# A change to a kernel

A Trainium2 kernel in raw Bass. Each change is traced through the code before it is run; then its result is given, and at the end why.

## The inputs

From the reference program:

~~~python
kernel_name = 'mk_decoder_preln_d2_seqx_r8_5e5c4a'
~~~

The reference program's inputs, by name, type and shape:

~~~text
x: float32 [4, 256, 256]
ctx_512: float32 [4, 256, 64]
L0_attn_q_w: float32 [2048, 256]
L0_attn_q_b: float32 [2048]
L0_attn_k_w: float32 [2048, 256]
L0_attn_k_b: float32 [2048]
L0_attn_v_w: float32 [2048, 256]
L0_attn_v_b: float32 [2048]
L0_attn_a_w: float32 [16, 256]
L0_attn_a_b: float32 [16]
L0_attn_b_w: float32 [16, 256]
L0_attn_b_b: float32 [16]
L0_attn_og_w: float32 [2048, 256]
L0_attn_o_w: float32 [256, 2048]
L0_attn_o_b: float32 [256]
L0_xattn_W_k: float32 [64, 64]
L0_xattn_b_k: float32 [64]
L0_xattn_ln_gamma: float32 [256]
L0_xattn_ln_beta: float32 [256]
L0_ffn_U: float32 [8, 256, 64]
L0_ffn_V: float32 [8, 64, 256]
L0_ffn_W1: float32 [256, 256]
L0_ffn_b1: float32 [256]
L0_ffn_W2: float32 [256, 8]
L0_ffn_b2: float32 [8]
L1_attn_Wqkv_w: float32 [768, 256]
L1_attn_Wqkv_b: float32 [768]
L1_attn_out_w: float32 [256, 256]
L1_attn_out_b: float32 [256]
L1_xattn_Wq: float32 [2048, 256]
L1_xattn_w_kc_q: float32 [16, 128, 192]
L1_xattn_w_kc_kv: float32 [16, 128, 64]
L1_xattn_W_qr: float32 [16, 192, 64]
L1_xattn_W_kr: float32 [16, 64, 64]
L1_xattn_Wo: float32 [256, 2048]
L1_ffn_w_gate: float32 [256, 8]
L1_ffn_w_gate_up: float32 [8, 256, 256]
L1_ffn_w_down: float32 [8, 128, 256]
L1_ffn_w_sh_gate_up: float32 [256, 1024]
L1_ffn_w_sh_down: float32 [512, 256]
~~~

## The kernel

This version passes the check below. Parts that the changes do not touch are left out, as marked.

~~~python
from contextlib import ExitStack, contextmanager
import concourse.bass as bass
from concourse import mybir
F32 = mybir.dt.float32
F32R = mybir.dt.float32r
ALU = mybir.AluOpType
ACT = mybir.ActivationFunctionType
AX_X = mybir.AxisListType.X
ds = bass.ds
P = 128
B, S, D = 4, 256, 256
T = B * S
NT = T // P
KT = D // P
# ... lines 15 to 25 left out
PAIRS = H1 // 2
ALL = PAIRS * B
OUT_AT = 5
BEHIND = 3
RING = 8
# ... lines 31 to 34 left out
CHUNKS = 2 * HP2
STEPS = 2 * CHUNKS
NQ = 32
BLOCKS = Q2 // NQ
TILES = 2 * Q2 // P
# ... lines 40 to 42 left out
E6, I6, SH6 = 8, 128, 512
SF = SH6 // P
UNITS = E6 + SF
# ... lines 46 to 61 left out
def ln_before(s, b):
    return B + WOVEN.index((s, b)) if s in (1, 2, 3) else B * s + b
class Chain:
    def __init__(self, eng, sem):
        self.eng, self.sem, self.n, self.loop = eng, sem, 0, None
    def value(self):
        if self.loop is None:
            return self.n
        i, first, start, per = self.loop
# ... lines 71 to 114 left out
        "a_w": tiles(g["L1_attn_Wqkv_w"].T),
# ... lines 116 to 158 left out
def decoder(nc, a, out):
    with ExitStack() as kept:
        def sb(name, shape, dt=F32):
            return kept.enter_context(nc.sbuf_tensor(name, shape, dt))
        def passing(stack, name, shape, dt=F32):
            return stack.enter_context(nc.sbuf_tensor(name, shape, dt))
        def sem(name):
            return kept.enter_context(nc.semaphore(name))
        bank = [kept.enter_context(nc.psum_tensor(f"bank{n}", [P, 512], F32)) for n in range(8)]
        X = sb("X", [P, NT, D])
        HN = sb("HN", [P, NT, D])
        HT = sb("HT", [P, KT, T])
# ... lines 171 to 179 left out
        with ExitStack() as at_end:
            passing(at_end, "big_first_half", [P, 8192])
            down_hi, down_lo = [passing(at_end, n, [P, E6, D], F32R) for n in ("down_hi", "down_lo")]
# ... lines 183 to 189 left out
        work = sb("work", [P, 9216])
        with ExitStack() as late:
            passing(late, "o_w_first_half", [P, H0 // 2, D])
            lat_hi, lat_lo = passing(late, "lat_hi", [P, T], F32R), passing(late, "lat_lo", [P, T], F32R)
        o_w = sb("o_w", [P, H0, D])
        with ExitStack() as late:
            x_lo = passing(late, "x_lo", [P, KT, T], F32R)
# ... lines 197 to 237 left out
        latT = sb("latT", [P, T])
# ... lines 239 to 270 left out
        wq = big[:, 12288:12288 + H2 * D].rearrange("p (h i) -> p h i", h=H2)
        wkc = work[:, 5376:5376 + H2 * Q2].rearrange("p (h q) -> p h q", h=H2)
        A = big[:, 0:HP2 * KT * 2 * Q2].rearrange("p (m k c) -> p m k c", m=HP2, k=KT)
        a_b = sb("a_b", [P, 6])
        a_bs = sb("a_bs", [P, 6])
        a_par = sb("a_par", [P, 2])
        aob_row = sb("aob_row", [P, D])
        a_q = work[:, 0:1024].rearrange("p (j m t) -> p j m t", j=2, m=KT)
        a_k = [work[:, 1024:2048].rearrange("p (o m t) -> p o m t", o=2, m=KT),
               o_w[:, H0 // 2:H0 // 2 + 4, :].rearrange("p (o m) t -> p o m t", o=2)]
        a_vT = work[:, 2048:2560].rearrange("p (m t) -> p m t", m=KT)
# ... lines 282 to 284 left out
        a_p = work[:, 4672:4672 + RING * TB * S].rearrange("p (n t s) -> p n t s", n=RING, t=TB)
        a_cT = HN[:, TB:2 * TB, :]
        a_pT = big[:, 8192:12288].rearrange("p (n l t) -> p n l t", n=8, l=TB)
        a_nm = sb("a_nm", [P, RING, TB])
        a_sum = sb("a_sum", [P, RING, TB])
        a_rc = sb("a_rc", [P, RING, TB])
        AS = [b[:, :].rearrange("p (t s) -> p t s", t=TB) for b in (bank[2], bank[3], bank[0], bank[6])]
# ... lines 292 to 297 stand in the diff
        l_rot = work[:, 3072:4608].rearrange("p (o t) -> p o t", o=TILES)
        l_p = work[:, 4608:6656].rearrange("p (n t l) -> p n t l", n=4, t=TB)
        l_pT = work[:, 6656:8704].rearrange("p (n j l t) -> p n j l t", n=2, j=2, l=TB)
        l_cT = big[:, 8192:16384].rearrange("p (m t) -> p m t", m=HP2)
# ... lines 302 to 304 left out
        LQ = bank[0:2]
# ... lines 306 to 311 left out
        e_gate = sb("e_gate", [P, KT, E6])
        e_rev = sb("e_rev", [P, E6])
        e_gu = big[:, 0:4096].rearrange("p (k e f) -> p k e f", k=KT, e=E6)
        e_sgu = big[:, 4096:6144].rearrange("p (k f) -> p k f", k=KT)
        e_dn = big[:, 6144:8192].rearrange("p (e d) -> p e d", e=E6)
        e_r = work[:, 8704:8704 + 6 * NT * E6].rearrange("p (n t e) -> p n t e", n=6, t=NT)
# ... lines 318 to 325 left out
        EL = bank[2][:, 0:NT * E6].rearrange("p (t e) -> p t e", t=NT)
        with ExitStack() as early:
            H_hi, H_lo = passing(early, "H_hi", [P, KT, T], F32R), passing(early, "H_lo", [P, KT, T], F32R)
            W_hi, W_lo = [passing(early, n, [P, 2, KT, 4 * D0], F32R) for n in ("W_hi", "W_lo")]
        with ExitStack() as last:
            E_hi = passing(last, "E_hi", [P, KT, T], F32R)
            passing(last, "Gw_end", [P, 1024])
            US_hi = passing(last, "US_hi", [P, KT, 2, SH6], F32R)
        Gw = sb("Gw", [P, HP2, TILES, P])
        with ExitStack() as mid:
            f_wvu = passing(mid, "f_wvu", [P, 2048])
            gam_row = passing(mid, "gam_row", [P, S])
            bet_row = passing(mid, "bet_row", [P, S])
            f_w1 = passing(mid, "f_w1", [P, KT, D])
            f_sel = passing(mid, "f_sel", [FK, FM, P])
            a_ow = passing(mid, "a_ow", [P, KT, D])
            a_w = passing(mid, "a_w", [P, KT, 3 * D])
        f_v = f_wvu[:, 0:1024].rearrange("p (k c) -> p k c", k=KT)
# ... lines 344 to 349 stand in the diff
        shared_hi = sb("shared_hi", [P, SF, D], F32R)
        def unit_part(u, of_experts, of_shared):
            if u < SF:
                return of_shared[:, :, :, u * P:u * P + P]
            return of_experts[:, :, u - SF]
        def unit_weights(u):
            if u < SF:
# ... lines 357 to 363 stand in the diff
        ld_w = sem("ld_w")
        ld_first = [sem(f"ld_first{n}") for n in range(2)]
        ld_b = [sem(f"ld_b{j}") for j in range(2)]
        h_hi = sem("h_hi")
# ... lines 368 to 375 left out
        ln_h = sem("ln_h")
        ln_tr = sem("ln_tr")
        ln_ht = sem("ln_ht")
# ... lines 379 to 411 left out
        ld_6 = sem("ld_6")
# ... lines 413 to 442 left out
        fo_read = sem("fo_read")
# ... lines 444 to 455 left out
        at_od = sem("at_od")
        as_rc = sem("as_rc")
        ap_ok = sem("ap_ok")
        ac_mm = sem("ac_mm")
# ... lines 460 to 464 left out
        xl_ok = sem("xl_ok")
        ah_ok = sem("ah_ok")
        al_ok = sem("al_ok")
        lb_mm = sem("lb_mm")
        lb_rot = sem("lb_rot")
        lb_add = sem("lb_add")
        lat_r = sem("lat_r")
# ... lines 472 to 494 left out
        eg_ok = sem("eg_ok")
# ... lines 496 to 499 left out
        d_hi = sem("d_hi")
        d_lo = sem("d_lo")
# ... lines 502 to 509 left out
        def _(sp):
# ... lines 511 to 520 left out
            for dst, src in ((ctxT, "ctxT"), (wk_T[:, :], "wk_T"), (bk_col[:, :], "bk")):
                sp.dma_start(dst, a[src]).then_inc(ld_cx, 16)
# ... lines 523 to 534 left out
            for dst, src in ((ctx_tok, "ctx"), (cos_k, "cos_k"), (sin_k, "sin_k")):
                sp.dma_start(dst, a[src]).then_inc(ld_k, 16)
            sp.wait_ge(pj_mm, NT * H0)
            for dst, src in ((gam_row, "gam"), (bet_row, "bet")):
                sp.dma_start(dst[:, :], a[src].partition_broadcast(P)).then_inc(ld_2, 16)
            for dst, src in ((f_w1[:], "f_w1"), (f_b1[:], "f_b1"), (f_w2[:], "f_w2"), (f_sel[:], "f_sel"), (f_v, "f_v"), (f_u, "f_u")):
                sp.dma_start(dst, a[src]).then_inc(ld_3, 16)
            sp.dma_start(f_b2[:, :], a["f_b2"].partition_broadcast(P)).then_inc(ld_3, 16)
            for dst, src in ((a_w, "a_w"), (a_b, "a_b"), (a_par, "a_par"), (a_ow, "a_ow"), (e_gate, "e_gate")):
                sp.dma_start(dst[:], a[src]).then_inc(ld_4, 16)
            for dst, src in ((aob_row, "aob"), (e_rev, "e_rev")):
                sp.dma_start(dst[:, :], a[src].partition_broadcast(P)).then_inc(ld_4, 16)
# ... lines 547 to 550 left out
            for dst, src in ((qr_T, "qr_T"), (kr_T, "kr_T")):
                sp.dma_start(dst, a[src]).then_inc(ld_g, 16)
            sp.dma_start(wq, a["wq"]).then_inc(ld_a, 16)
            for dst, src in ((kc_kv, "kc_kv"), (wo_T, "wo_T")):
                sp.dma_start(dst, a[src]).then_inc(ld_p, 16)
# ... lines 556 to 561 left out
            sp.wait_ge(lb_rot, TILES * CHUNKS)
            sp.dma_start(e_dn, a["e_dn"]).then_inc(ld_6, 16)
            for b in range(B):
                sp.wait_ge(ey_ok, E6 * b + E6)
# ... lines 566 to 568 left out
        def _(pool):
            nc.gpsimd.memset(half[:, :], -0.5).then_inc(consts, 1)
            pool.wait_ge(consts, 1)
            def ln_power(s, b, place=None):
                at = TB * b if place is None else place
                pool.wait_ge(ln_ve, ln_before(s, b) + 1)
                nc.gpsimd.tensor_tensor(ln_r[:, at:at + TB], ln_var[:, at:at + TB], half[:, 0:TB],
                                        ALU.pow).then_inc(ln_pw, 1)
            def weights_lo(h, j, src):
                pool.wait_ge(w_hi, h + 1)
                nc.gpsimd.tensor_tensor(W_lo[:, j].rearrange("p k c -> p (k c)"), src,
                                        W_hi[:, j].bitcast(F32).rearrange("p k c -> p (k c)"), ALU.subtract).then_inc(w_lo, 1)
# ... lines 581 to 594 left out
            pool.wait_ge(ln_h, B)
# ... lines 596 to 626 left out
            pool.wait_ge(fo_read, B)
            nc.gpsimd.memset(work[:, 2560:4672], 0.0).then_inc(consts, 1)
            pool.wait_ge(ln_h, 4 * B)
            pool.wait_ge(ld_4, 16 * 7)
            nc.gpsimd.tensor_tensor(X[:, :, :], X[:, :, :], aob_row[:, :].unsqueeze(1).broadcast_to([P, NT, D]),
                                    ALU.add).then_inc(x_bias, 1)
            def normalise(K):
                pool.wait_ge(as_rc, K + 1)
                for n in (2 * K, 2 * K + 1):
                    nc.gpsimd.tensor_tensor(a_p[:, n % RING], a_p[:, n % RING],
                                            a_rc[:, n % RING, :].unsqueeze(2).broadcast_to([P, TB, S]), ALU.mult).then_inc(ap_ok, 1)
            def latent_input_lo(b):
                pool.wait_ge(xh_ok, b + 1)
                pool.wait_ge(ln_ht, ln_before(4, b) + 1)
                cols = slice(b * S, b * S + S)
                nc.gpsimd.tensor_tensor(x_lo[:, :, cols], HT[:, :, cols], x_hi[:, :, cols].bitcast(F32), ALU.subtract).then_inc(xl_ok, 1)
            def fused_lo(p, k):
                pool.wait_ge(ah_ok, KT * p + k + 1)
                nc.gpsimd.tensor_tensor(A_lo[:, p % 2, k, :], A[:, p, k, :], A_hi[:, p % 2, k, :].bitcast(F32), ALU.subtract).then_inc(al_ok, 1)
            for K in range(ALL):
                b, k = divmod(K, PAIRS)
                if b and k == OUT_AT:
                    ln_power(4, b - 1, 0)
                normalise(K)
                if b > 1 and k == 0:
                    latent_input_lo(b - 2)
# ... lines 653 to 662 stand in the diff
                for j in range(2):
                    n = (2 * s + j) % 4
                    nc.gpsimd.tensor_tensor(l_p[:, n], l_p[:, n], l_rc[:, n, :].unsqueeze(2).broadcast_to([P, TB, S]),
                                            ALU.mult).then_inc(lp_ok, 1)
            def layer_norm_lo(b):
                pool.wait_ge(e_hi, b + 1)
                cols = slice(b * S, b * S + S)
                nc.gpsimd.tensor_tensor(E_lo[:, :, cols], HT[:, :, cols], E_hi[:, :, cols].bitcast(F32), ALU.subtract).then_inc(e_lo, 1)
            def unit_lo(u):
                pool.wait_ge(u_hi, u + 1)
                for k in range(KT):
                    ins = nc.gpsimd.tensor_tensor(unit_part(u, UE_lo, US_lo)[:, k], unit_weights(u)[:, k],
                                                  unit_part(u, UE_hi, US_hi)[:, k].bitcast(F32), ALU.subtract)
                ins.then_inc(u_lo, 1)
            def shared_down_lo(n):
                pool.wait_ge(ds_hi, 1)
                nc.gpsimd.tensor_tensor(shared_lo[:, n], e_sdn[:, n], shared_hi[:, n].bitcast(F32), ALU.subtract).then_inc(ds_lo, 1)
# ... lines 680 to 688 stand in the diff
                    rotated((s + 3) // 2)
                if s == STEPS - 1:
                    ln_power(5, 0)
                scaled(s)
# ... lines 693 to 715 stand in the diff
            def ln_stats(s, b, place=None):
                at = TB * b if place is None else place
                two = slice(at, at + TB)
                for i in range(TB):
                    ins = nc.vector.bn_stats(ln_stat[:, at + i, :], X[:, ds(TB * b + i, 1), :].rearrange("p o c -> p (o c)"))
                link(ins)
                if place is not None:
# ... lines 723 to 726 left out
                nc.vector.tensor_scalar(ln_var[:, two], ln_mv[:, two, 1], LN_EPS, None, ALU.add).then_inc(ln_ve, 1)
            def ln_apply(s, b, place=None):
                at = TB * b if place is None else place
                two = slice(at, at + TB)
                v.wait_ge(ln_pw, ln_before(s, b) + 1)
# ... lines 732 to 740 left out
                ins.then_inc(ln_h, 1)
# ... lines 742 to 747 left out
            def input_lo(b):
                v.wait_ge(h_hi, b + 1)
                cols = slice(b * S, b * S + S)
                nc.vector.tensor_tensor(H_lo[:, :, cols], bank[6 + b % 2][:, :].rearrange("p (k t) -> p k t", k=KT),
                                        H_hi[:, :, cols].bitcast(F32), ALU.subtract).then_inc(h_lo, 1)
# ... lines 753 to 794 left out
            def take_tile(h, j, t, after, bias_after):
# ... lines 796 to 800 left out
                nc.vector.tensor_tensor(qk_tok[t // 4][:, t % 4, :], PJ[t % 3][:, 0:2 * D0], qkv_b[:, j, 0:2 * D0],
                                        ALU.add).then_inc(qkv_ok, 1)
                nc.vector.tensor_tensor(v_tok[:, j, t, :], PJ[t % 3][:, 2 * D0:3 * D0], qkv_b[:, j, 2 * D0:3 * D0],
                                        ALU.add).then_inc(pj_read, 1)
            def head_rows(h, j, after, pairs):
                for t in range(NT):
# ... lines 807 to 818 left out
                    if t == 4:
# ... lines 820 to 822 left out
                        if after == 1:
                            v.wait_ge(kvn_mm, 1)
                            nc.vector.tensor_tensor(kv[:, :, :], bank[5][:, :].rearrange("p (t c) -> p t c", t=NT),
                                                    bk_row[:, :].unsqueeze(1).broadcast_to([P, NT, XC]), ALU.add).then_inc(kvn_ok, 1)
# ... lines 827 to 848 left out
            nc.vector.tensor_scalar(w, u, 1.0, None, ALU.add).then_inc(bt_w, 1)
# ... lines 850 to 879 left out
            def similarity(b):
# ... lines 881 to 890 left out
                nc.vector.tensor_scalar(x_v[:, 0, :], x_mv[:, :, 1], X0_EPS, None, ALU.add).then_inc(xs_ve, 1)
# ... lines 892 to 917 left out
            def mixture(b):
# ... lines 919 to 923 left out
                nc.vector.tensor_tensor(lg, lg, f_st[:, 0, :].unsqueeze(2).broadcast_to(wide), ALU.subtract).then_inc(fl_ex, 1)
# ... lines 925 to 934 left out
            def add_mixture(b):
                v.wait_ge(fo_mm, b + 1)
                nc.vector.tensor_tensor(X[:, TB * b:TB * b + TB, :], X[:, TB * b:TB * b + TB, :], FO, ALU.add).then_inc(fo_read, 1)
                v.wait_ge(fo_read, b + 1)
            def add_out(t):
                v.wait_ge(o_mm, t + 1)
                nc.vector.tensor_tensor(X[:, t, :], X[:, t, :], bank[t % 2][:, 0:D], ALU.add).then_inc(o_read, 1)
# ... lines 942 to 964 left out
            nc.vector.tensor_scalar(a_bs[:, 4:6], a_b[:, 2:4], a_par[:, 1:2], None, ALU.mult).then_inc(a_bias, 1)
# ... lines 966 to 995 left out
            def value_rows(b):
                v.wait_ge(av_tr, b + 1)
                for n in range(TB * KT):
                    src = bank[1][:, n * P:n * P + P].rearrange("p (g o c) -> p o g c", g=4, o=2)
# ... lines 1000 to 1022 left out
            def attend_self(b):
                v.wait_ge(ao_mm, b + 1)
                xb = X[:, ds(TB * b, TB), :]
                src = AB if b < B - 1 else AB_last
# ... lines 1027 to 1033 left out
            def rope_wide(n, o):
                i = TILES * n + o
                v.wait_ge(lb_mm, i + 1)
                if o == 0 and n:
                    v.wait_ge(lb_add, n)
                nc.vector.tensor_tensor(l_pr[:, 2 * o:2 * o + 2, :].rearrange("p n (b s) -> p n b s", b=2),
                                        LQ[i % 2][:, :].rearrange("p (b s) -> p b s", b=2).unsqueeze(1).broadcast_to([P, 2, 2, S]),
                                        rope[:, 2 * o:2 * o + 2, :].unsqueeze(2).broadcast_to([P, 2, 2, S]),
                                        ALU.mult).then_inc(lb_rot, 1)
            def rope_mixed(n):
                i = TILES * n + 2
                v.wait_ge(lb_mm, i + 1)
                src = LQ[i % 2][:, :].rearrange("p (b s) -> p b s", b=2)
                out = l_pr[:, 4:6, :].rearrange("p n (b s) -> p n b s", b=2)
                low, high = slice(0, P // 2), slice(P // 2, P)
                nc.vector.tensor_tensor(out[:, 0], src, rope[:, 4, :].unsqueeze(1).broadcast_to([P, 2, S]), ALU.mult)
                for at, to in ((low, high), (high, low)):
                    ins = nc.vector.tensor_tensor(out[to, 1], src[at], rope[at, 5, :].unsqueeze(1).broadcast_to([P // 2, 2, S]),
                                                  ALU.mult)
                ins.then_inc(lb_rot, 1)
            def query_lo(n):
                for j in range(2):
                    at, to = slice(XC * j, XC * j + XC), slice(XC - XC * j, 2 * XC - XC * j)
                    v.wait_ge(lu_hi, 2 * n + j + 1)
                    nc.vector.tensor_tensor(l_u[to, n % 2, j, :], LU[at, :], l_u[at, n % 2, j, :].bitcast(F32),
                                            ALU.subtract).then_inc(lu_ok, 1)
# ... lines 1060 to 1063 left out
            def row_scale(s):
                two = slice(2 * s % 4, 2 * s % 4 + 2)
                v.wait_ge(ls_exp, 2 * s + 2)
                nc.vector.reciprocal(l_rc[:, two, :], l_sum[:, two, :]).then_inc(ls_rc, 1)
            def add_latent(t):
                v.wait_ge(lf_mm, t + 1)
                nc.vector.tensor_tensor(X[:, t, :], X[:, t, :], LF[t][:, 0:D], ALU.add).then_inc(lf_read, 1)
# ... lines 1071 to 1084 stand in the diff
                if s % 2 == 0:
                    n = (s + 4) // 2
                    if n < CHUNKS:
                        rope_wide(n, 1)
                    row_scale(s)
                    if n < CHUNKS:
                        rope_mixed(n)
                else:
                    n = (s + 5) // 2
                    if s // 2 + 1 < CHUNKS:
                        query_lo(s // 2 + 1)
                    if s == STEPS - 1:
                        ln_apply(5, 0)
                    row_scale(s)
                    if n < CHUNKS:
                        rope_wide(n, 0)
                if s >= STEPS - 2:
                    b = s - (STEPS - 2)
# ... lines 1103 to 1117 left out
            def route_logits():
                v.wait_ge(er_mm, B)
                link(nc.vector.tensor_reduce(mx, EL, AX_X, ALU.max))
                nc.vector.tensor_tensor(lg, EL, mx.unsqueeze(2).broadcast_to(wide), ALU.subtract).then_inc(er_sub, 1)
            def route_first():
                v.wait_ge(er_exp, 1)
                link(nc.vector.tensor_reduce(sm, ex, AX_X, ALU.add))
# ... lines 1125 to 1127 left out
            def route_second():
                link(nc.vector.scalar_tensor_tensor(out=lg.rearrange("p t e -> p (t e)"), in0=one1.rearrange("p t e -> p (t e)"),
                                                    scalar=-4.0, in1=p.rearrange("p t e -> p (t e)"), op0=ALU.mult, op1=ALU.add))
                first_best(lg, b2, one2, sc, mi)
            def route_weights():
                link(nc.vector.tensor_tensor(one1, one1, one2, ALU.add))
                link(nc.vector.tensor_tensor(sm, b1, b2, ALU.add))
                link(nc.vector.reciprocal(rc, sm))
                link(nc.vector.tensor_scalar(rc, rc, 0.5, None, ALU.mult))
                link(nc.vector.tensor_tensor(p, p, one1, ALU.mult))
# ... lines 1138 to 1145 stand in the diff
                                        ALU.subtract).then_inc(ea_lo, 1)
            def gated_unit(b, u):
                U = UNITS * b + u
                n = u % 2
                v.wait_ge(eg_th, U + 1)
                link(nc.vector.scalar_tensor_tensor(out=e_sg[:, n, :], in0=e_th[:, n, :], scalar=1.0, in1=EG[n][:, 0, :],
                                                    op0=ALU.add, op1=ALU.mult))
                nc.vector.tensor_tensor(e_act[:, n, :], e_sg[:, n, :], EG[n][:, 1, :], ALU.mult).then_inc(eg_ok, 1)
            def add_expert(b, e):
                v.wait_ge(ed_mm, UNITS * b + SF + e + 1)
                if e:
                    v.wait_ge(ey_ok, E6 * b + e)
                else:
                    v.wait_ge(es_ok, b + 1)
                for t in range(TB):
                    xt = X[:, ds(TB * b + t, 1), :].rearrange("p o d -> p (o d)")
                    ins = nc.vector.scalar_tensor_tensor(out=xt, in0=EY[e % 2][:, t, :],
                                                         scalar=e_comb[:, ds(TB * b + t, 1), e].rearrange("p o -> p o"), in1=xt,
                                                         op0=ALU.mult, op1=ALU.add)
                ins.then_inc(ey_ok, 1)
            def add_shared(b):
                v.wait_ge(ed_mm, UNITS * b + SF)
                for t in range(TB):
                    xt = X[:, ds(TB * b + t, 1), :].rearrange("p o d -> p (o d)")
                    ins = nc.vector.scalar_tensor_tensor(out=xt, in0=ES[t][:, 0:D], scalar=0.5, in1=xt,
                                                         op0=ALU.mult, op1=ALU.add)
                ins.then_inc(es_ok, 1)
            def moe_batch(b, after):
                for u in range(UNITS):
                    if after or u:
                        gated_lo(UNITS * b + u - 1, UNITS + u - 1)
                    gated_unit(b, u)
                    if u < 2 and after:
                        add_expert(b - 1, E6 - 2 + u)
                    if u == SF + 1:
                        add_shared(b)
                    if u >= SF + 2:
                        add_expert(b, u - SF - 2)
                    if not after:
                        if u == 2:
                            route_logits()
                        if u == 3:
                            route_first()
                        if u == 4:
# ... lines 1190 to 1199 stand in the diff
            add_latent(6)
            ln_apply(5, 2)
            add_latent(7)
            v.wait_ge(lf_read, NT)
            ln_rows(5, 3)
            moe_batch(0, False)
            with nc.vector.Fori(1, B) as b, link.over(b, 1, B, UNITS):
                moe_batch(b, True)
            gated_lo(UNITS * B - 1, UNITS - 1)
            add_expert(B - 1, E6 - 2)
            add_expert(B - 1, E6 - 1)
        @block.scalar
        def _(act):
            def ln_columns(s, b, src):
                act.wait_ge(ln_tr, ln_before(s, b) + 1)
                nc.scalar.copy(HT[:, :, ds(S * b, S)], src[:, :].rearrange("p (k t) -> p k t", k=KT)).then_inc(ln_ht, 1)
            def weights_hi(h, j, after, src=w_new):
                if src is w_new:
# ... lines 1218 to 1222 left out
                nc.scalar.copy(W_hi[:, j].rearrange("p k c -> p (k c)"), src).then_inc(w_hi, 1)
            def input_hi(b):
                act.wait_ge(ln_tr, b + 1)
                nc.scalar.copy(H_hi[:, :, b * S:b * S + S], bank[6 + b % 2][:, :].rearrange("p (k t) -> p k t", k=KT)).then_inc(h_hi, 1)
# ... lines 1227 to 1229 left out
            def context_columns_T(n):
                act.wait_ge(ld_cx, 16 * 4)
                act.wait_ge(kvt_mm, n + 1)
                nc.scalar.activation(kvT[:, 512 * n:512 * n + 512], bank[5 - n][0:XC, :], ACT.Identity,
                                     bias=bk_col[:, :]).then_inc(kvt_ok, 1)
# ... lines 1235 to 1248 left out
            def columns(h, n):
                act.wait_ge(tq_mm, 4 * h + n + 1)
                nc.scalar.copy(qkT[:, :, n * S:n * S + S], TQ).then_inc(tq_ok, 1)
# ... lines 1252 to 1293 left out
            def latent_turned(n):
                act.wait_ge(lat_mm, n + 1)
                nc.scalar.copy(latT[:, 512 * n:512 * n + 512], bank[2 + n][:, :]).then_inc(latT_ok, 1)
            for n in range(2):
                latent_turned(n)
            def context_out(b):
                act.wait_ge(xo_mm, b + 1)
                nc.scalar.activation(x_oT[:, b % 2, :], XO[0:XC, 0:S], ACT.Copy, scale=X0_SCALE).then_inc(xo_ok, 1)
# ... lines 1302 to 1313 left out
            def ranks(b, n):
                act.wait_ge(fx_mm, 2 * b + n + 1)
                nc.scalar.copy(f_vx[:, 2 * n:2 * n + 2, :], FX[n]).then_inc(fx_ok, 1)
# ... lines 1317 to 1319 left out
            def mixture_columns(b):
                act.wait_ge(fa_tr, b + 1)
                nc.scalar.copy(f_aT, FT).then_inc(fa_T, 1)
# ... lines 1323 to 1382 left out
            keep_next(12, 13)
            mixture_columns(3)
            keep_next(14, 17)
            ln_columns(3, 2, turned)
# ... lines 1387 to 1404 stand in the diff
                next_columns(0, kind)
            ln_columns(3, B - 1, bank[7])
            def context_columns(b, m):
                act.wait_ge(ac_mm, KT * b + m + 1)
                nc.scalar.copy(a_cT[:, m, :], AC[:, m, :]).then_inc(ac_T, 1)
            def attend_exps(K):
                b, k = divmod(K, PAIRS)
                if BEHIND <= K < ALL + BEHIND:
                    act.wait_ge(at_mm, 2 * (K - BEHIND) + 1)
                    nc.scalar.copy(a_pT[:, 2 * ((K - BEHIND) % 4)], AT[0]).then_inc(at_ev, 1)
                for n in (2 * K, 2 * K + 1):
                    if K < ALL:
                        act.wait_ge(as_nm, n + 1)
                        for t in range(TB):
                            ins = nc.scalar.activation(a_p[:, n % RING, t, :], AS[n % 4][:, t, :], ACT.Exp,
                                                       bias=a_nm[:, n % RING, t:t + 1], accum_out=a_sum[:, n % RING, t:t + 1])
# ... lines 1421 to 1424 left out
                        context_columns(b - 1, 0)
                if b < B - 1 and k in PROJECTED[0:3]:
                    next_columns(b + 1, PROJECTED.index(k))
                if 1 <= b < B and k == LN_AT:
# ... lines 1429 to 1434 stand in the diff
                nc.scalar.copy(HT[:, :, S * b:S * b + S], src[:, :].rearrange("p (k t) -> p k t", k=KT)).then_inc(ln_ht, 1)
            def fused_hi(p, k):
                if p >= 2:
                    act.wait_ge(lb_mm, TILES * last_use(p - 2) + TILES)
                nc.scalar.copy(A_hi[:, p % 2, k, :], A[:, p, k, :]).then_inc(ah_ok, 1)
            for K in range(ALL + BEHIND):
                attend_exps(K)
            context_columns(B - 1, 1)
            def query_hi(n):
                act.wait_ge(lu_mm, n + 1)
                for j in range(2):
                    at = slice(XC * j, XC * j + XC)
                    nc.scalar.copy(l_u[at, n % 2, j, :], LU[at, :]).then_inc(lu_hi, 1)
            def step_exps(s):
                for j in range(2):
                    act.wait_ge(ls_nm, 2 * s + j + 1)
                    n = (2 * s + j) % 4
                    for t in range(TB):
                        ins = nc.scalar.activation(l_p[:, n, t, :], LS[j][:, t, :], ACT.Exp, bias=l_nm[:, n, t:t + 1],
                                                   accum_out=l_sum[:, n, t:t + 1])
                    ins.then_inc(ls_exp, 1)
            def turned(s, j):
                act.wait_ge(lt_mm, 2 * s + j + 1)
                nc.scalar.copy(l_pT[:, s % 2, j], LT[j]).then_inc(lt_ok, 1)
            def chunk_attended(n):
                p, c = chunk(n)
                act.wait_ge(lv_mm, n + 1)
                nc.scalar.copy(l_cT[:, p, 2 * S * c:2 * S * c + 2 * S], LC[:, :, :].rearrange("p n t -> p (n t)")).then_inc(lc_ok, 1)
            def attended(s):
                p, b = step(s)
                act.wait_ge(lv_mm, attended_by(s))
                nc.scalar.copy(l_cT[:, p, b * S:b * S + S], LC[:, s % 2, :]).then_inc(lc_ok, 1)
            def layer_norm_hi(b):
                ln_columns(5, b, LNB[b])
                act.wait_ge(ln_ht, ln_before(5, b) + 1)
# ... lines 1470 to 1477 stand in the diff
                    query_hi(s // 2 + 1)
                if s < STEPS:
                    step_exps(s)
                if 1 <= s <= STEPS:
# ... lines 1482 to 1486 left out
                if 1 <= s <= STEPS:
# ... lines 1488 to 1492 left out
                if s == 6:
                    act.wait_ge(ld_s, 16)
                    nc.scalar.copy(shared_hi[:, :, :], e_sdn[:, :, :]).then_inc(ds_hi, 1)
                if s == STEPS - 1:
                    layer_norm_hi(0)
                if s == STEPS + 1:
                    layer_norm_hi(1)
                if s == STEPS - 2:
# ... lines 1501 to 1513 stand in the diff
                    act.wait_ge(ed_mm, U - 2)
                nc.scalar.copy(act_hi[:, n % 3], e_act[:, n % 2]).then_inc(ea_hi, 1)
# ... lines 1516 to 1526 stand in the diff
            for u in range(2, UNITS):
                gated_hi(u - 1, u - 1, u >= 4)
                if u == 3:
                    route_exp()
                if u == 4:
                    down_weights_hi(1)
                unit_tanh(0, u)
            with nc.scalar.Fori(1, B) as b:
                for u in range(UNITS):
                    gated_hi(UNITS * b + u - 1, UNITS + u - 1, True)
                    unit_tanh(b, u)
            gated_hi(UNITS * B - 1, UNITS - 1, True)
        @block.tensor
        def _(pe):
            mm = nc.tensor.matmul
            def ln_turn(s, b, dst, place=None, behind=1):
                if s or b >= 2:
                    pe.wait_ge(ln_ht, ln_before(s, b) - behind)
                pe.wait_ge(ln_h, ln_before(s, b) + 1)
# ... lines 1546 to 1550 left out
                ins.then_inc(ln_tr, 1)
# ... lines 1552 to 1554 left out
            def beta_product(b):
                if b == 0:
                    pe.wait_ge(ld_bt, 16 * 2)
                pe.wait_ge(ln_ht, b + 1)
# ... lines 1559 to 1564 left out
            def context_keys(n):
# ... lines 1566 to 1568 left out
                mm(bank[5 - n][0:XC, :], wk_T[:, :], ctxT[:, 512 * n:512 * n + 512], start=True, stop=True).then_inc(kvt_mm, 1)
# ... lines 1570 to 1587 left out
            def project_gate(h, j, n, after):
                if not after:
                    pe.wait_ge(ln_ht, n + 3)
# ... lines 1591 to 1661 left out
            def context_product(b):
                pe.wait_ge(ln_ht, ln_before(1, b) + 1)
# ... lines 1664 to 1685 left out
            def ffn_hidden(b):
                pe.wait_ge(ln_ht, ln_before(2, b) + 1)
# ... lines 1688 to 1720 left out
            def ffn_out(b):
                pe.wait_ge(fa_ok, 2 * b + 2)
                if b:
                    pe.wait_ge(fo_read, b)
# ... lines 1725 to 1742 left out
            def product_M(dst, n):
                if n == 0:
                    pe.wait_ge(ld_p, 16 * 2)
                for m in range(2 * n, 2 * n + 2):
                    for j in range(2):
                        ins = mm(dst[j * XC:j * XC + XC, (m % 2) * D:(m % 2) * D + D], kc_kv[:, 2 * m + j, :], wo_T[:, 2 * m + j, :],
# ... lines 1749 to 1759 left out
                    product_A(WP[i % 2], m // KT, m % KT)
                else:
                    product_M(WP[i % 2], m)
            def fuse_next(first, last):
# ... lines 1764 to 1780 stand in the diff
                    for t in range(TB):
                        for m in range(KT):
                            ins = nc.tensor.transpose(bank[1][:, t * D + m * P:t * D + m * P + P], a_vT[:, m, t * P:t * P + P], ident[:, :])
                    ins.then_inc(av_tr, 1)
# ... lines 1785 to 1911 left out
            def quad_values(Q):
# ... lines 1913 to 1924 left out
                if k % 2:
                    ins.then_inc(ac_mm, 1)
# ... lines 1927 to 1934 left out
            def latent_tile(n, o):
                p, c = chunk(n)
                i = TILES * n + o
                if o == 0 and n == first_use(p):
                    pe.wait_ge(al_ok, KT * p + KT)
                if o == 0:
                    pe.wait_ge(xl_ok, 2 * c + 2)
                if i >= 2:
                    pe.wait_ge(lb_rot, i - 1)
                for k in range(KT):
                    for m, (a_part, x_part) in enumerate(((A_hi, x_hi), (A_hi, x_lo), (A_lo, x_hi))):
                        ins = mm(LQ[i % 2][:, :], a_part[:, p % 2, k, o * P:o * P + P], x_part[:, k, 512 * c:512 * c + 512],
                                 start=(k == 0 and m == 0), stop=(k == KT - 1 and m == 2))
                ins.then_inc(lb_mm, 1)
            for K in range(ALL + BEHIND + 1):
                b, k = divmod(K, PAIRS)
                if K < ALL:
                    pair_scores(K)
                if BEHIND <= K < ALL + BEHIND:
# ... lines 1954 to 1956 left out
                if 1 <= b < B and k == OUT_AT:
                    pe.wait_ge(av_ok, min(b + 2, B))
                    project_out(b - 1, AB)
# ... lines 1960 to 1963 left out
                    quad_values((K - BEHIND) // 2 - 1)
                if K == ALL:
                    pe.wait_ge(as_exp, H1 * B)
                    latent_tile(0, 0)
# ... lines 1968 to 1973 stand in the diff
                if n:
                    pe.wait_ge(lu_ok, 2 * n)
                for o in range(TILES):
                    ins = mm(LU[:, :], Gw[:, chunk(n)[0], o, :], l_rot[:, o, :], start=(o == 0), stop=(o == TILES - 1))
                ins.then_inc(lu_mm, 1)
            def step_scores(s):
                b, n = step(s)[1], s // 2
                at = S * (b % 2)
# ... lines 1982 to 1984 left out
                for j in range(2):
                    for t in range(TB):
                        for m, part in enumerate((lat_hi, lat_lo)):
                            ins = mm(LS[j][:, t, :], l_u[:, n % 2, j, at + t * P:at + t * P + P], part[:, b * S:b * S + S],
# ... lines 1989 to 2015 left out
            def latent_out(t):
                pe.wait_ge(lc_ok, attended_by((STEPS - 6, STEPS - 5, STEPS - 2, STEPS - 1)[t // TB]))
                if t >= 2:
                    pe.wait_ge(lf_read, 5 if t == 7 else min(t, 4) - 1)
                for m in range(HP2):
                    ins = mm(LF[t][:, 0:D], l_cT[:, m, t * P:t * P + P], Mw[:, m, :], start=(m == 0), stop=(m == HP2 - 1))
                ins.then_inc(lf_mm, 1)
            def expert_up(b, u, after):
                U = UNITS * b + u
                if after or u >= 2:
                    pe.wait_ge(eg_ok, U - 1)
# ... lines 2027 to 2030 left out
                for gu in range(2):
                    for k in range(KT):
                        w_hi, w_lo = unit_part(u, UE_hi, US_hi), unit_part(u, UE_lo, US_lo)
                        for m, (w_part, x_part) in enumerate(((w_hi, E_hi), (w_hi, E_lo), (w_lo, E_hi))):
                            ins = mm(EG[u % 2][:, gu, :], w_part[:, k, gu, :], x_part[:, k, ds(b * S, S)],
                                     start=(k == 0 and m == 0), stop=(k == KT - 1 and m == 2))
                ins.then_inc(eg_mm, 1)
            def router(b):
                pe.wait_ge(ln_ht, ln_before(5, max(b, 1)) + 1)
                for t in range(TB * b, TB * b + TB):
# ... lines 2041 to 2055 stand in the diff
            pe.wait_ge(ac_T, KT * B)
# ... lines 2057 to 2062 stand in the diff
                    step_values(s - 2)
                if 1 <= s <= STEPS:
                    step_turn(s - 1, 0)
                if s % 2 == 0 and s // 2 + 2 < CHUNKS:
                    latent_tile(s // 2 + 2, 2)
                if s % 2 and (s + 5) // 2 < CHUNKS:
                    latent_tile((s + 5) // 2, 0)
                if 1 <= s <= STEPS:
                    step_turn(s - 1, 1)
                if s % 2 == 0 and s // 2 + 1 < CHUNKS:
                    latent_query(s // 2 + 1)
                if s % 2 and (s + 5) // 2 < CHUNKS:
                    latent_tile((s + 5) // 2, 1)
                if s in (STEPS - 3, STEPS - 2):
                    for t in {STEPS - 3: (0, 1), STEPS - 2: (2, 3)}[s]:
                        latent_out(t)
                if s == STEPS - 1:
                    pe.wait_ge(lu_ok, 2 * CHUNKS)
# ... lines 2081 to 2094 left out
            def expert_down(b, u, after):
                pe.wait_ge(ea_lo, UNITS * b + u + 1)
                if not after:
                    if u < SF:
                        pe.wait_ge(ds_lo, SF)
                    else:
                        pe.wait_ge(d_lo, (u - SF) // 4 + 1)
                if u == 0 and after:
                    pe.wait_ge(es_ok, b)
                if u >= SF and (after or u >= SF + 2):
                    pe.wait_ge(ey_ok, E6 * b + u - SF - 1)
# ... lines 2106 to 2144 left out
~~~

## The check

Each version is built for the chip and then run in the instruction-level simulator with its race detector on. The run must end, and the outputs must be finite and agree with the reference within bounds. A version can fail by a data race, a semaphore race, a deadlock, NaN or inf, wrong values, a read of memory that it has not written, or a refusal by the build. The simulator fills memory that was never written with NaN and refuses most reads of bytes that still belong to an earlier tile. The race detector takes semaphore waits and drains, with what follows from them, as order. Queue order serves between TensorE's matmuls and transposes, except in the row-tile case below; on another engine it does not order a compute instruction's write after an earlier compute instruction's read, whatever the distance. It also counts as data races, when nothing orders them, two engines on one PSUM bank and 32-partition quadrant, reads included; two matmuls from different row tiles of one tiling mode into one bank and quadrant; and two Pool instructions in which different Q7 cores both read or both write the same 16 partitions, the cores being counted from each operand's start partition. A wait on an engine's compute instruction covers its earlier compute instructions. Most reads of SBUF or PSUM bytes last written under another tensor's name are refused, padding included.

## Change 1, to the kernel above

~~~diff
--- before.py
+++ after.py
@@ -292,6 +292,7 @@
         AT = [b[:, :].rearrange("p (l t) -> p l t", l=TB) for b in bank[4:6]]
         AC = bank[7][:, :].rearrange("p (m t) -> p m t", m=KT)
         AB = bank[1][:, :].rearrange("p (m t) -> p m t", m=KT)
+        AB_first = [b[:, :].rearrange("p (m t) -> p m t", m=KT) for b in (bank[1], bank[4], bank[5])]
         AB_last = bank[2][:, :].rearrange("p (m t) -> p m t", m=KT)
         rope = big[:, 6144:6144 + 6 * S].rearrange("p (n s) -> p n s", n=6)
         l_pr = work[:, 0:3072].rearrange("p (n t) -> p n t", n=6)
@@ -344,6 +345,8 @@
         f_u = f_wvu[:, 1024:2048].rearrange("p (m d) -> p m d", m=FM)
         x_hi = sb("x_hi", [P, KT, T], F32R)
         l_u = sb("l_u", [P, 2, 2, 512], F32R)
+        with ExitStack() as last:
+            down_first_hi, down_first_lo = [passing(last, n, [P, E6 // 2, D], F32R) for n in ("down_first_hi", "down_first_lo")]
         A_hi = sb("A_hi", [P, 2, KT, 2 * Q2], F32R)
         A_lo = sb("A_lo", [P, 2, KT, 2 * Q2], F32R)
         e_sdn = sb("e_sdn", [P, SF, D])
@@ -357,7 +360,13 @@
                 return e_sgu[:, :, :].rearrange("p k (g f) -> p k g f", g=2)[:, :, :, u * P:u * P + P]
             return e_gu[:, :, u - SF, :].rearrange("p k (g f) -> p k g f", g=2)
         def down_part(u, of_experts, of_shared):
-            return of_shared[:, u, :] if u < SF else of_experts[:, u - SF, :]
+            if u < SF:
+                return of_shared[:, u, :]
+            first = down_first_hi if of_experts is down_hi else down_first_lo
+            return first[:, u - SF, :] if u < SF + E6 // 2 else of_experts[:, u - SF, :]
+        def down_half(n, of_experts):
+            first = down_first_hi if of_experts is down_hi else down_first_lo
+            return of_experts[:, E6 // 2:E6] if n else first[:, :]
         ld_x = [sem(f"ld_x{b}") for b in range(B)]
         ld_c = sem("ld_c")
         ld_1 = sem("ld_1")
@@ -653,10 +662,16 @@
                 if A_AT < K <= A_AT + 4:
                     fused_lo((K - A_AT - 1) // KT, (K - A_AT - 1) % KT)
             def rotated(n):
-                pool.wait_ge(lb_rot, TILES * n + 3)
+                pool.wait_ge(lb_rot, TILES * n + (3 if n else 2))
                 if n:
                     pool.wait_ge(lu_mm, n)
-                nc.gpsimd.tensor_tensor(l_rot[:, 0:2, :], l_pr[:, 0:2, :], l_pr[:, 2:4, :], ALU.add)
+                if n == 0:
+                    nc.gpsimd.tensor_tensor(l_rot[:, 0, :], l_pr[:, 0, :], l_pr[:, 2, :], ALU.add)
+                    pool.wait_ge(ac_mm, KT * B)
+                    nc.gpsimd.tensor_tensor(l_rot[:, 1, :], l_pr[:, 1, :], l_pr[:, 3, :], ALU.add)
+                    pool.wait_ge(lb_rot, 3)
+                else:
+                    nc.gpsimd.tensor_tensor(l_rot[:, 0:2, :], l_pr[:, 0:2, :], l_pr[:, 2:4, :], ALU.add)
                 nc.gpsimd.tensor_tensor(l_rot[:, 2, :], l_pr[:, 4, :], l_pr[:, 5, :], ALU.add).then_inc(lb_add, 1)
             def scaled(s):
                 pool.wait_ge(ls_rc, s + 1)
@@ -680,9 +695,8 @@
             latent_input_lo(B - 2)
             pool.wait_ge(lat_r, 1)
             nc.gpsimd.tensor_tensor(lat_lo[:, :], latT[:, :], lat_hi[:, :].bitcast(F32), ALU.subtract).then_inc(lat_r, 1)
+            rotated(0)
             ln_power(4, B - 1, 0)
-            rotated(0)
-            latent_input_lo(B - 1)
             rotated(1)
             for s in range(STEPS):
                 if s % 2 and (s + 3) // 2 < CHUNKS:
@@ -693,23 +707,25 @@
                 if s % 4 == 0 and 2 <= s // 4 + 2 < HP2:
                     for k in range(KT):
                         fused_lo(s // 4 + 2, k)
-                if s >= STEPS - 2:
-                    unit_lo(2 * (s - STEPS + 2))
-                    unit_lo(2 * (s - STEPS + 2) + 1)
+                if s == STEPS - 2:
+                    unit_lo(0)
+                    unit_lo(1)
                 if 8 <= s < 8 + 2 * SF and s % 2 == 0:
                     shared_down_lo((s - 8) // 2)
             ln_power(5, 1)
             pool.wait_ge(ln_h, ln_before(5, 1) + 1)
             layer_norm_lo(0)
-            for u in range(4, 9):
+            for u in range(2, 6):
                 unit_lo(u)
+            layer_norm_lo(1)
             ln_power(5, 2)
-            for u in range(9, UNITS):
+            for u in range(6, 11):
                 unit_lo(u)
             ln_power(5, 3)
-            pool.wait_ge(ln_h, ln_before(5, 3) + 1)
-            for b in range(1, B):
-                layer_norm_lo(b)
+            pool.wait_ge(eg_ok, 8)
+            layer_norm_lo(2)
+            unit_lo(11)
+            layer_norm_lo(3)
         @block.vector
         def _(v):
             link = Chain(v, dve)
@@ -1071,14 +1087,18 @@
             v.wait_ge(ld_t, 16)
             rope_wide(0, 0)
             rope_wide(0, 1)
+            rope_mixed(0)
             attend_self(B - 1)
             ln_stats(4, B - 1, 0)
-            rope_mixed(0)
             ln_apply(4, B - 1, 0)
             rope_wide(1, 0)
             rope_wide(1, 1)
+            v.wait_ge(ln_ht, 5 * B)
+            last_batch = slice((B - 1) * S, B * S)
+            nc.vector.tensor_tensor(x_lo[:, :, last_batch], bank[3][:, :].rearrange("p (k t) -> p k t", k=KT),
+                                    x_hi[:, :, last_batch].bitcast(F32), ALU.subtract).then_inc(xl_ok, 1)
+            query_lo(0)
             rope_mixed(1)
-            query_lo(0)
             rope_wide(2, 0)
             for s in range(STEPS):
                 row_max(s)
@@ -1138,8 +1158,8 @@
                 link(nc.vector.tensor_tensor(e_comb[:, :, :], p, rc.unsqueeze(2).broadcast_to(wide), ALU.mult))
             def down_weights_lo(n):
                 v.wait_ge(d_hi, n + 1)
-                nc.vector.tensor_tensor(down_lo[:, 4 * n:4 * n + 4], e_dn[:, 4 * n:4 * n + 4],
-                                        down_hi[:, 4 * n:4 * n + 4].bitcast(F32), ALU.subtract).then_inc(d_lo, 1)
+                nc.vector.tensor_tensor(down_half(n, down_lo), e_dn[:, 4 * n:4 * n + 4],
+                                        down_half(n, down_hi).bitcast(F32), ALU.subtract).then_inc(d_lo, 1)
             def gated_lo(U, n):
                 v.wait_ge(ea_hi, U + 1)
                 nc.vector.tensor_tensor(act_lo[:, n % 3], e_act[:, n % 2], act_hi[:, n % 3].bitcast(F32),
@@ -1190,10 +1210,10 @@
                             route_second()
                         if u == 5:
                             route_weights()
-                            down_weights_lo(0)
                         if u == 8:
                             down_weights_lo(1)
             add_latent(4)
+            down_weights_lo(0)
             add_latent(5)
             v.wait_ge(lf_read, 6)
             ln_stats(5, 2)
@@ -1387,18 +1407,19 @@
             keep_next(18, 27)
             def next_columns(b, kind):
                 act.wait_ge(a_mm, 3 * b + kind + 1)
+                src = AB if b else AB_first[kind]
                 if kind == 0:
                     for m in range(KT):
-                        ins = nc.scalar.activation(a_q[:, b % 2, m, :], AB[:, m, :], ACT.Identity, bias=a_bs[:, m:m + 1],
+                        ins = nc.scalar.activation(a_q[:, b % 2, m, :], src[:, m, :], ACT.Identity, bias=a_bs[:, m:m + 1],
                                                    scale=D1 ** -0.5)
                 elif kind == 1:
                     for o in range(2):
                         for m in range(KT):
-                            ins = nc.scalar.activation(a_k[b % 2][:, o, m, :], AB[:, m, :], ACT.Identity,
+                            ins = nc.scalar.activation(a_k[b % 2][:, o, m, :], src[:, m, :], ACT.Identity,
                                                        bias=a_bs[:, 2 + 2 * o + m:3 + 2 * o + m], scale=a_par[:, o:o + 1])
                 else:
                     for m in range(KT):
-                        ins = nc.scalar.activation(a_vT[:, m, :], AB[:, m, :], ACT.Identity, bias=a_b[:, 4 + m:5 + m])
+                        ins = nc.scalar.activation(a_vT[:, m, :], src[:, m, :], ACT.Identity, bias=a_b[:, 4 + m:5 + m])
                 ins.then_inc(a_ok, 1)
             act.wait_ge(a_bias, 1)
             for kind in range(3):
@@ -1429,6 +1450,8 @@
                     latent_columns(b - 1, bank[1])
                 if A_AT <= K < A_AT + 4:
                     fused_hi((K - A_AT) // KT, (K - A_AT) % KT)
+                if K == ALL:
+                    nc.scalar.copy(lat_hi[:, :], latT[:, :]).then_inc(lat_r, 1)
             def latent_columns(b, src):
                 act.wait_ge(ln_tr, ln_before(4, b) + 1)
                 nc.scalar.copy(x_hi[:, :, S * b:S * b + S], src[:, :].rearrange("p (k t) -> p k t", k=KT)).then_inc(xh_ok, 1)
@@ -1470,8 +1493,8 @@
                 nc.scalar.copy(E_hi[:, :, b * S:b * S + S], HT[:, :, b * S:b * S + S]).then_inc(e_hi, 1)
             def unit_hi(u):
                 nc.scalar.copy(unit_part(u, UE_hi, US_hi), unit_weights(u)).then_inc(u_hi, 1)
-            nc.scalar.copy(lat_hi[:, :], latT[:, :]).then_inc(lat_r, 1)
-            latent_columns(B - 1, bank[3])
+            act.wait_ge(ln_tr, ln_before(4, B - 1) + 1)
+            nc.scalar.copy(x_hi[:, :, S * (B - 1):S * B], bank[3][:, :].rearrange("p (k t) -> p k t", k=KT)).then_inc(ln_ht, 1)
             query_hi(0)
             for s in range(STEPS + 2):
                 if s % 2 and s // 2 + 1 < CHUNKS:
@@ -1501,13 +1524,13 @@
                     act.wait_ge(lu_mm, CHUNKS)
                     act.wait_ge(ld_u, 32)
                 if s >= STEPS - 2:
-                    for u in ((0, 1), (2, 3), (4, 5, 6, 7), (8, 9, 10, 11))[s - STEPS + 2]:
+                    for u in ((0, 1), (), (2, 3, 4, 5), (6, 7, 8, 9, 10, 11))[s - STEPS + 2]:
                         unit_hi(u)
             def route_exp():
                 act.wait_ge(er_sub, 1)
                 nc.scalar.activation(e_r[:, 1], e_r[:, 0], ACT.Exp).then_inc(er_exp, 1)
             def down_weights_hi(n):
-                nc.scalar.copy(down_hi[:, 4 * n:4 * n + 4], e_dn[:, 4 * n:4 * n + 4]).then_inc(d_hi, 1)
+                nc.scalar.copy(down_half(n, down_hi), e_dn[:, 4 * n:4 * n + 4]).then_inc(d_hi, 1)
             def gated_hi(U, n, after):
                 act.wait_ge(eg_ok, U + 1)
                 if after:
@@ -1516,11 +1539,12 @@
             def unit_tanh(b, u):
                 act.wait_ge(eg_mm, UNITS * b + u + 1)
                 nc.scalar.activation(e_th[:, u % 2, :], EG[u % 2][:, 0, :], ACT.Tanh, scale=0.5).then_inc(eg_th, 1)
+            act.wait_ge(ld_6, 16)
+            act.wait_ge(lb_mm, TILES * CHUNKS)
+            down_weights_hi(0)
             layer_norm_hi(2)
             unit_tanh(0, 0)
-            act.wait_ge(ld_6, 16)
             act.wait_ge(lf_mm, NT)
-            down_weights_hi(0)
             unit_tanh(0, 1)
             gated_hi(0, 0, False)
             layer_norm_hi(3)
@@ -1764,17 +1788,18 @@
                 for i in range(first, last + 1):
                     fuse(i)
             def project(b, kind):
-                if kind:
+                if kind and (b or kind == 3):
                     pe.wait_ge(a_ok, 3 * b + kind)
                 elif not b:
                     pe.wait_ge(ln_ht, ln_before(3, 0) + 1)
+                    pe.wait_ge(fo_read, B)
                 else:
                     pe.wait_ge(av_ok, b)
                     pe.wait_ge(ln_ht, 4 * B + max(0, b - 2))
                 if kind < 3:
                     for m in range(KT):
                         for k in range(KT):
-                            ins = mm(AB[:, m, :], a_w[:, k, kind * D + m * P:kind * D + m * P + P], HT[:, k, b * S:b * S + S],
+                            ins = mm((AB if b else AB_first[kind])[:, m, :], a_w[:, k, kind * D + m * P:kind * D + m * P + P], HT[:, k, b * S:b * S + S],
                                      start=(k == 0), stop=(k == KT - 1))
                     ins.then_inc(a_mm, 1)
                 else:
@@ -1968,6 +1993,7 @@
                 if K == ALL + 2:
                     pe.wait_ge(ln_ht, ln_before(4, B - 2) + 1)
                     latent_tile(0, 1)
+            latent_tile(0, 2)
             project_out(B - 1, AB_last)
             def latent_query(n):
                 pe.wait_ge(lb_add, n + 1)
@@ -2041,15 +2067,13 @@
                     for k in range(KT):
                         ins = mm(EL[:, t, :], HT[:, k, t * P:t * P + P], e_gate[:, k, :], start=(k == 0), stop=(k == KT - 1))
                 ins.then_inc(er_mm, 1)
-            latent_tile(0, 2)
             latent_tile(1, 0)
             latent_tile(1, 1)
             pe.wait_ge(ao_read, B)
+            latent_query(0)
             ln_turn(4, B - 1, bank[3], 0, 0)
-            latent_query(0)
             latent_tile(1, 2)
             latent_tile(2, 0)
-            latent_tile(2, 1)
             pe.wait_ge(lat_r, 2)
             pe.wait_ge(ln_ht, 5 * B)
             pe.wait_ge(at_ev, ALL)
@@ -2057,6 +2081,8 @@
             for s in range(STEPS + 2):
                 if s < STEPS:
                     step_scores(s)
+                if s == 0:
+                    latent_tile(2, 1)
                 if s >= 3 and s % 2 and (s - 3) // 2 < JOINED:
                     chunk_values((s - 3) // 2)
                 if s - 2 >= 2 * JOINED:
~~~

### Trace

1. Hunks in order.
 - `AB_first`: banks 1, 4, 5.
 - `down_first_hi/lo`: a released stack in front of `A_hi`, `A_lo`.
 - `down_part`, `down_half`: experts 0-3 go to the new tensors.
 - `rotated(0)`: split in three, waits `lb_rot` 2, `ac_mm`, `lb_rot` 3.
 - Pool order: `rotated(0)` before `ln_power(4, B - 1, 0)`; `latent_input_lo(B - 1)` removed.
 - Pool tail: `unit_lo` and `layer_norm_lo` reordered, `ln_h` wait replaced by `eg_ok` 8.
 - Vector: `rope_mixed(0)` earlier; last `x_lo` from bank 3; `query_lo(0)` before `rope_mixed(1)`; `down_weights_lo(0)` after `add_latent(4)`.
 - Scalar: `next_columns` source; `lat_hi` copy at K == ALL; last `x_hi` increments `ln_ht`; `unit_hi` grouping; `down_weights_hi(0)` early.
 - PE: `project` waits; `latent_tile(0, 2)`, `latent_query(0)`, `latent_tile(2, 1)` moved.

2. New tensors. TILES = 3 gives Q2 = 192, so `A_hi` and `A_lo` are 2·2·384 = 1536 words each. `down_first_hi` takes words 0-1023 of that area, `down_first_lo` 1024-2047. There is no growth. Who still reads A? Only `latent_tile`, 3 per chunk. Scalar waits `lb_mm` TILES * CHUNKS before `down_weights_hi(0)`; the Vector write waits `d_hi` 1 behind it. Pool's `fused_lo` reads of `A_hi` precede `al_ok`, which PE awaited before those tiles. The bytes are rewritten under the new name before `expert_down` reads them behind `d_lo` 1.

3. Down indexing. u = 4..7 reads `first[:, 0..3]`, u = 8..11 reads `down_hi[:, 4..7]`. `down_half(1)` writes exactly 4..7. The second half is at big 8192 on, under `l_cT`; `act.wait_ge(lf_mm, NT)` still stands before `down_weights_hi(1)`. Half 0 no longer touches `l_cT`, so its removed wait is not needed. `e_dn` is covered by `ld_6` 16.

4. Can `down_weights_lo(0)` deadlock? Scalar must first finish its step loop, including `layer_norm_hi(1)`. That needs `ln_apply(5, 1)` on Vector, which is not printed; the printed tail from `add_latent(4)` on applies only (5,2) and (5,3), so (5,1) is earlier in lines left out. `ld_6` needs `lb_rot` complete, done in the loop. `latent_out(7)` needs `lf_read` 5, given by `add_latent(4)` before the new wait. No cycle shows.

5. `AB_first`. The old `project(0, 1)` and `(0, 2)` waited `a_ok`; now all three kinds wait `ln_ht` and `fo_read` B. Each has its own bank, so no write meets a Scalar read among them. Does bank 4 or 5 still hold mixture data? `fo_read` 4 follows the last `ffn_out`, behind all mixture products. `WP` and the turned bank of layer norm (3,2) are left out, so their banks cannot be judged. `project(0, 3)` waits `a_ok` 3, which frees banks 1, 4 and 5 before the transposes and before later AT use, provided it precedes the pair loop as its values require. Whether `ffn_out(3)` is issued before `project(0, 0)` is left out; Scalar's order, `mixture_columns(3)` well before `next_columns(0, kind)`, agrees with it.

6. `rotated(0)`. `rope_wide(0, 0)` fills `l_pr` 0,1 and `(0, 1)` fills 2,3; `lb_rot` 2 covers l_pr[0] + l_pr[2]. `l_rot[0]` is work 3072-3583, inside 2560-4671, which Pool zeroed for padded values. The layout of that area is left out. Two buffers of 1056 words put batch 3 at 3616 on, and batch 2 below. PE's tile (0,1), issued at K = ALL + 2, is behind all batch 2 value products. `l_rot[1]`, 3584-4095, crosses the border and is behind `ac_mm` KT * B. `rope_mixed(0)` writes work 2048-3071 behind `lb_mm` 3, a tile issued after the whole pair loop. The third add waits `lb_rot` 3, and `rope_wide(1, 0)` waits `lb_add` 1, which covers all three Pool reads.

7. `lat_hi` at K == ALL. Its 1024 words lie at `o_w[H0 // 2]`, exactly `a_k[1]`, which batch 3 scores read. Scalar has waited `as_nm` up to 2 * ALL at K = ALL - 1, and each maximum follows its scores. So every `a_k[1]` read is complete. `lat_r` goes 1 by Scalar, 2 by Pool as before.

8. Last `x_lo`. `x_hi` is copied from bank 3 with the 20th `ln_ht`; Vector waits `ln_ht` 5 * B, then reads bank 3 and `x_hi`. Scalar's and Vector's reads are thus ordered. `HT` for (4,3) is not written, and its only printed reader, `latent_input_lo(B - 1)`, is gone. `xh_ok` now ends at 3, the greatest printed wait. One PSUM input and one SBUF input are legal on Vector.

9. Who overwrites bank 3? PE's `ln_ht` 20 covers only Scalar's read. The next tiles use banks 0 and 1. Then `step_scores(0)` reads `l_u`, whose last writer `query_lo(0)` now follows the bank 3 subtraction; its wait lines are left out, but a `lu_ok` wait there also covers the earlier Vector read. `latent_query(0)` moved before the turn: `LU` is not printed, but formerly it was written with no wait for bank 3's reader, so it should be another bank.

10. `xl_ok` has two writers now. Pool's third increment is before `rotated(0)`, and Vector passed `lb_add` 1 before its own, so the order is fixed. Waits are for 2 and 4: 2 has passed at tile (0,0), before the bank 3 turn exists.

11. Start-up trips. PE: tile (0,2) needs `lb_rot` 1; (1,0) 2; (1,1) 3, from `rope_mixed(0)`, now before `attend_self`. Then `ao_read`, `latent_query(0)` with `lb_add` 1, turn, (1,2) with `lb_rot` 4, (2,0) with 5 and perhaps `xl_ok` 4. Vector reaches the subtraction after tiles (1,0), (1,1), needing nothing later than the turn. `query_lo(0)` needs `lu_mm` 1, issued before the turn. Tile (2,1) needs `lb_rot` 6, `rope_mixed(1)`, which needs tile (1,2). At s = 0 (2,1) precedes (2,2), keeping the count order. Pool's `ln_power(4, 3)` needs only `ln_stats` after `rotated(0)`.

12. Pool tail. Units go 0,1; 2-5; 6-10; 11, Scalar's in the same order and no earlier than before. `eg_ok` 8 needs units 0-7, whose `u_lo` 8 and `e_lo` 1 are already given, and `ln_power(5, 3)` is before it. Unit 11 needs `u_lo` 12, given after `e_hi` 3, which Scalar makes before `unit_tanh(0, 1)`. `layer_norm_lo(1)` loses the (5,3) `ln_h` wait; its data is covered by `e_hi` 2, while where `E_lo` lies is left out. `layer_norm_lo(0)` writes that same tensor even earlier.

13. Weighing. No printed line gives a fault. The riskiest new access is Vector's read of bank 3, closed by `query_lo(0)` standing after it and the `lu_ok` needed by the scores; next are banks 4 and 5 in `project(0, ...)` and `l_rot[0]` over the value area, which rest partly on unseen lines. If one fails it would be a race. The forecast is a pass.

Verdict before the run: it passes the check (chance of passing: 77 in 100).

### Result

The version passed the check. It also gave the right result on a Trainium2 chip.

## Why change 1 passed

A near version failed with a data race:

~~~text
RaceCondition: Single-core race (core 0)
WRITE(work) without proper synchronization with prior op READ(work) which is PE instruction #2511, but this WRITE is only synchronized with PE instructions through #2510.
Prior Instruction I-6450 :  PE Matmult wait:S[at_od]>=32 out=[dt.float32@bank7_set+256:[[512, 32], [1, 256]]] in=[dt.float32@big_set+10240:[[16384, 128], [1, 256]], dt.float32@work_set+4000:[[9216, 128], [1, 32]]] start_tensor_calc=False stop_tensor_calc=False tile_size=(128, 32) tile_position=(0, 0) 
[cut]
~~~

From that version to this one:

~~~diff
--- before.py
+++ after.py
@@ -666,7 +666,11 @@
                 if n:
                     pool.wait_ge(lu_mm, n)
-                nc.gpsimd.tensor_tensor(l_rot[:, 0:2, :], l_pr[:, 0:2, :], l_pr[:, 2:4, :], ALU.add)
                 if n == 0:
+                    nc.gpsimd.tensor_tensor(l_rot[:, 0, :], l_pr[:, 0, :], l_pr[:, 2, :], ALU.add)
+                    pool.wait_ge(ac_mm, KT * B)
+                    nc.gpsimd.tensor_tensor(l_rot[:, 1, :], l_pr[:, 1, :], l_pr[:, 3, :], ALU.add)
                     pool.wait_ge(lb_rot, 3)
+                else:
+                    nc.gpsimd.tensor_tensor(l_rot[:, 0:2, :], l_pr[:, 0:2, :], l_pr[:, 2:4, :], ALU.add)
                 nc.gpsimd.tensor_tensor(l_rot[:, 2, :], l_pr[:, 4, :], l_pr[:, 5, :], ALU.add).then_inc(lb_add, 1)
             def scaled(s):
~~~

The easiest place to break is Pool's early rotation of chunk 0. `rotated(0)` now starts at `lb_rot` 2, so it is ordered only behind latent tile (0,1), which PE issues inside the pair loop at `K == ALL + 2`. Batch 3's value products can still be unfinished.

`l_rot` begins at work 3072 with 512 words per tile, so `l_rot[:, 0]` is 3072-3583 and `l_rot[:, 1]` is 3584-4095. The message's prior read starts at `work_set+4000` and is 32 words wide. It therefore covers 4000-4031, inside tile 1 only. Its output is bank 7, where `AC` lies.

The near version added tiles 0 and 1 in one instruction after `lb_rot` 2. That write was ordered with PE only through #2510, while the read is #2511. The printed part of the message does not name the writer, but the combined add is the only write that the repair changes, and its output covers 4000-4031.

Here the add is split. Tile 1 is written after `pool.wait_ge(ac_mm, KT * B)`, that is 8, the last increment of the value products into `AC`. By the check's rule a wait on an engine's compute instruction covers its earlier compute instructions, so #2511 is covered. Tile 0 needs no such wait if the batch 3 values start at 3616. In the old kernel `lb_rot` 3 protected both tiles, because tile (0,2) was issued after the whole loop.

The trace in hindsight. Step 6 decided it: it placed `l_rot[1]` at 3584-4095 and closed it with `ac_mm` KT * B. Its two buffers of 1056 words were inferred from the zeroed 2560-4671; the read at 4000 fits the upper buffer, and the pass supports leaving tile 0 without the wait. Step 13 ranked bank 3 as riskiest and this area below it, though the near run failed here.

Step 3 is false in "The second half is at big 8192 on": `down_hi` starts at 8192, so its experts 4-7 start at 9216. They still lie under `l_cT`, so its conclusion stands.

Steps 4, 5, 9 and 12 rested partly on left-out lines (`ln_apply(5, 1)`, the `WP` banks, the bank of `LU`, the place of `E_lo`). The pass shows no fault there in the simulator, and the chip run gave the right result.

To carry over. When a wait is lowered so that a write into reused memory starts earlier, compute each written slice's word range and find which of the old reads the weaker wait still covers; a slice that reaches past that needs a wait or an explicit drain that covers its last reader.
